# A change to a kernel

A Trainium2 kernel in Tile. Each change is traced through the code before it is run; then its result is given, and at the end why.

## The inputs

From the reference program:

~~~python
kernel_name = 'mk_adaln_ffn_d1_seqx_r4_7f282e'
_drawn_inputs = setup_inputs
def setup_inputs(seed: int=0):
    np.random.seed(seed)
    _w = jnp.asarray
    def _rec_inputs():
        import jax
        import jax.numpy as jnp
        _rk = jax.random.key(seed)
        x = -7.109e-05 + 0.9999 * jax.random.normal(jax.random.fold_in(_rk, 1), (32, 64, 1024), jnp.float32)
        _lenS = 64 - jax.random.randint(jax.random.fold_in(_rk, 7), (32,), 0, max(1, 64 // 4) + 1, jnp.int32)
        _lenS2 = 64 - jax.random.randint(jax.random.fold_in(_rk, 8), (32,), 0, max(1, 64 // 4) + 1, jnp.int32)
        itok_B_0_15 = jax.random.randint(jax.random.fold_in(_rk, 11), (32,), 0, 16, jnp.int32)
        return (x, itok_B_0_15)
    x, itok_B_0_15 = _rec_inputs()
    def _L0_cond_setup():
        import jax, jax.numpy as jnp
        import numpy as np
        B, C, T = (64, 64, 1024)
        S, D = (16, 64)
        key = jax.random.key(seed)
        k1, k2, k3 = jax.random.split(key, 3)
        x = jax.random.normal(k1, (B, C, T), dtype=jnp.float32)
        condition = jax.random.randint(k2, (B,), 0, S, dtype=jnp.int64)
        bound = float(np.sqrt(6.0 / C))
        weights = jax.random.uniform(k3, (S, C, D), dtype=jnp.float32, minval=-bound, maxval=bound)
        return {'x': x, 'condition': condition, 'weights': weights}
    _L0_cond_all = _L0_cond_setup()
    _L0_cond_in = {k: v for k, v in _L0_cond_all.items() if k in ('weights',)}
    del _L0_cond_all
    def _L0_ffn_setup():
        import jax, jax.numpy as jnp
        import numpy as np
        B, S, D, F = (4, 512, 1024, 4096)
        key = jax.random.key(seed)
        k = jax.random.split(key, 5)
        scale_in = 1.0 / np.sqrt(D)
        scale_out = 1.0 / np.sqrt(F)
        return {'input': jax.random.normal(k[0], (B, S, D), dtype=jnp.float32), 'inter_w': jax.random.normal(k[1], (D, F), dtype=jnp.float32) * scale_in, 'inter_b': jax.random.normal(k[2], (F,), dtype=jnp.float32) * 0.02, 'output_w': jax.random.normal(k[3], (F, D), dtype=jnp.float32) * scale_out, 'output_b': jax.random.normal(k[4], (D,), dtype=jnp.float32) * 0.02}
    _L0_ffn_all = _L0_ffn_setup()
    _L0_ffn_in = {k: v for k, v in _L0_ffn_all.items() if k in ('inter_w', 'inter_b', 'output_w', 'output_b')}
    del _L0_ffn_all
    return {'x': x, 'itok_B_0_15': itok_B_0_15, 'L0_cond_weights': _L0_cond_in['weights'], 'L0_ffn_inter_w': _L0_ffn_in['inter_w'], 'L0_ffn_inter_b': _L0_ffn_in['inter_b'], 'L0_ffn_output_w': _L0_ffn_in['output_w'], 'L0_ffn_output_b': _L0_ffn_in['output_b']}
def setup_inputs(seed=0):
    import zlib
    import numpy as np
    out = dict(_drawn_inputs(seed))
    spreads = {}
    factors = {'L0_ffn_inter_b': 5.585, 'L0_ffn_output_b': 3.976}
    for name, (base, spread) in spreads.items():
        noise = np.random.default_rng([zlib.crc32(name.encode()), seed]).standard_normal(out[name].shape)
        drawn = base * np.exp(spread * noise) if base else spread * noise
        out[name] = jnp.asarray(drawn.astype(out[name].dtype))
    for name, factor in factors.items():
        out[name] = (out[name] * factor).astype(out[name].dtype)
    return out
~~~

## The kernel

This version passes the check below. Parts that the changes do not touch are left out, as marked.

~~~python
from contextlib import ExitStack
import concourse.bass as bass
import concourse.tile as tile
from concourse import mybir
from concourse.bass import ts
from concourse._compat import with_exitstack
from concourse.masks import make_identity
F32 = mybir.dt.float32
I32 = mybir.dt.int32
AF = mybir.ActivationFunctionType
ALU = mybir.AluOpType
PSUM = bass.MemoryType.PSUM
DRAM = bass.MemoryType.DRAM
LEFT = {1: "11", 2: "12", 3: "s4", 4: "22", 5: "s1", 6: "s2", 7: "s3"}
RIGHT = {1: "11", 2: "21", 3: "22", 4: "t4", 5: "t1", 6: "t2", 7: "t3"}
OUTER = (1, 2, 6, 7, 4, 5, 3)
INNER = (
    (0, 1, "A", True, (0, 0)),
    (1, 2, "B", True, (0, 0)),
    (2, 5, "C", True, (1, 1)),
    (3, 6, "A", False, (0, 1)),
    (5, 3, "C", False, (0, 1)),
    (6, 7, "A", False, (1, 1)),
    (11, 4, "A", False, (1, 0)),
)
SUBS = ((0, 0), (0, 1), (1, 0), (1, 1))
STATE = {
    1: ((("X", None),), None),
    2: ((("D", "X"),), ("D", (0, 0))),
    6: ((("X", "X"),), None),
    7: ((("V", "X"),), None),
    4: ((("D", "V"),), ("D", (1, 0))),
    5: ((("V", "V"), ("X", "X")), ("V", (1, 1))),
    3: ((("X", "X"),), ("X", (0, 1))),
}
MID = (1, 2, 5, 6, 4, 7, 3)
MID_STATE = {
    1: (("X", None),),
    2: (("D", "X"),),
    5: (("Z", None),),
    6: (("X", "X"),),
    4: (("Y", "X"),),
    7: (("X", "Z"), ("Y", "Y")),
    3: (("Z", "Z"),),
# ... lines 45 to 50 stand in the diff
    tc: tile.TileContext,
    x: bass.AP,
    cond: bass.AP,
    cond_w: bass.AP,
    inter_w: bass.AP,
    inter_b: bass.AP,
    output_w: bass.AP,
    output_b: bass.AP,
    out: bass.AP,
):
    nc = tc.nc
    P = 128
    B, C, T = x.shape
    S, _, D = cond_w.shape
    F = inter_w.shape[1]
    assert 2 * C == P and 2 * D == P
    NR = B // 2
    NH = 2
    HR = NR // NH
    NK = T // P
    KQ = NK // 2
    W = 256
    NG = F // (8 * P)
    MAXP = 1024
    dram = ctx.enter_context(tc.tile_pool(name="dram", bufs=1, space=DRAM))
    YD = {"11": 0, "21": 1, "12": 2, "22": 3, "t1": 2, "t2": 4, "t3": 5, "t4": 6}
    y1_d = [dram.tile([P, KQ, 2 * W], F32, name=f"y1_d{n}") for n in range(7)]
    y1_t1 = dram.tile([P, KQ, 2 * W], F32, name="y1_t1")
    hs_d = {
        (n, A, Bo): dram.tile([P, NH, NG, 2, W], F32, name=f"hs_d{n}{A}{Bo}")
        for n in range(7) for A in range(2) for Bo in range(2)
    }
    w2_d = {
        (n, A): dram.tile([2, P, 2, NG, W], F32, name=f"w2_d{n}{A}")
        for n in range(7) for A in range(2)
    }
    HS = {"11": 0, "12": 1, "22": 2, "s1": 3, "s2": 4, "s3": 5, "s4": 6}
    WT = {"11": 0, "21": 1, "22": 2, "t1": 3, "t2": 4, "t3": 5, "t4": 6}
    x_rows = x.rearrange("(i j) c t -> i (j c) t", j=2)
    out_rows = out.rearrange("(i j) c t -> i (j c) t", j=2)
    w1_v = inter_w.rearrange("(k p) f -> p k f", p=P)
    w2_v = output_w.rearrange("(s A a u p) n -> a A s u p n", A=2, a=2, u=2, p=P)
    table = cond_w.rearrange("s c d -> (s c) d")
    const = ctx.enter_context(tc.tile_pool(name="const", bufs=1))
# ... lines 95 to 97 left out
    wsel_l = const.tile([P, NL, D], F32, name="wsel_l")
    wpool = ctx.enter_context(tc.tile_pool(name="w", bufs=6))
    cpool = ctx.enter_context(tc.tile_pool(name="c", bufs=14))
    left1 = ctx.enter_context(ExitStack())
    misc = left1.enter_context(tc.tile_pool(name="misc", bufs=2))
    w1i = left1.enter_context(tc.tile_pool(name="w1i", bufs=8))
    yq = ctx.enter_context(tc.tile_pool(name="yq", bufs=7, side="right"))
    right1 = ctx.enter_context(ExitStack())
    yia = right1.enter_context(tc.tile_pool(name="yia", bufs=3, side="right"))
    x0 = right1.enter_context(ExitStack())
    xpool = x0.enter_context(tc.tile_pool(name="x0", bufs=6, side="right"))
    early = x0.enter_context(tc.tile_pool(name="early", bufs=1, side="right"))
    cond_sb = early.tile([P, B], I32, name="cond_sb")
# ... lines 111 to 119 stand in the diff
    def run():
        for _, _, fn, args in sorted(steps, key=lambda e: e[:2]):
            fn(*args)
        steps.clear()
    def add(eng, o, a, b, sub=False):
        eng.tensor_tensor(o, a, b, ALU.subtract if sub else ALU.add)
    def cut(t):
        n = t.shape[1]
        step = min(n, max(1, MAXP // t.shape[2]))
        return [slice(i, i + step) for i in range(0, n, step)]
    def pool_add(o, a, b, sub=False):
# ... lines 131 to 140 stand in the diff
        e = {}
        v = nc.vector
        def one():
            e.update(get())
            e["p"] = to_psum(e["12"])
        def two():
            add(v, e["t3"], e["22"], e["p"], sub=True)
        def three():
            add(v, e["t1"], e["p"], e["11"], sub=True)
            e["p"] = to_psum(e["11"])
        def four():
            add(v, e["t2"], e["p"], e["t3"])
            e["p"] = to_psum(e["21"])
        def five():
            add(v, e["t4"], e["p"], e["t2"], sub=True)
        for j, f in enumerate((one, two, three, four, five)):
            at(time + j * gap, f)
    def blk(q, a, b):
        return q[:, 2 * a : 2 * a + 2, ts(b, W)]
    def lblk(q, a, b):
        return blk(q, b, a)
    def start_rows():
        nc.sync.dma_start(cond_sb, cond[None, :].to_broadcast([P, B]))
        cond_v = cond_sb.rearrange("p (i j) -> p j i", j=2)
        for j in range(2):
            half = slice(j * C, (j + 1) * C)
            nc.gpsimd.iota(row_c[half, :], [[0, NR]], channel_multiplier=1)
        for j in range(2):
            half = slice(j * C, (j + 1) * C)
            nc.vector.scalar_tensor_tensor(
                rows[half, :], cond_v[half, j, :], float(C), row_c[half, :],
                op0=ALU.mult, op1=ALU.add,
            )
    def wsel(i):
        return wsel_e[:, i, :] if i < NR - NL else wsel_l[:, i - (NR - NL), :]
    def gather(i):
        nc.gpsimd.indirect_dma_start(
            out=wsel(i),
            out_offset=None,
# ... lines 180 to 204 stand in the diff
        Y[a, n] = yq.tile([P, KQ, 2 * W], F32, tag="yq", name=f"y{n}_{a}")
        if n == "12":
# ... lines 207 to 216 stand in the diff
                nc.tensor.matmul(
                    out[j][:, k, :],
                    XT[i][half, ts(k, P)],
                    wsel(i)[half, :],
                    start=True,
                    stop=True,
                )
        PY[i] = out
    def mixed(i):
        a, r = divmod(i, HR)
        Bo, c = divmod(r, HR // 2)
        if a == 0:
            dests = [Y[0, f"{ko + 1}{Bo + 1}"][:, :, ts(c, P)] for ko in range(2)]
        else:
            if c % 2 == 0:
                YS[i // 2] = misc.tile([P, NK, 2 * P], F32, tag="m8", name=f"ys{i}")
            dests = [YS[i // 2][:, ts(ko, KQ), ts(c % 2, P)] for ko in range(2)]
        for ko in range(2):
            o = dests[ko].rearrange("p k (j d) -> p k j d", j=2)
            for j in range(2):
                v = PY[i][j][:, ts(ko, KQ), :]
                if ko == 0:
                    nc.scalar.copy(o[:, :, j, :], v)
                else:
                    nc.vector.tensor_copy(o[:, :, j, :], v)
    def load_later(i):
        t = misc.tile([P, 2, T], F32, tag="m8", name=f"xl{i}")
# ... lines 244 to 252 stand in the diff
            if j == 0:
                nc.scalar.copy(o, PY[i][j])
            else:
                nc.vector.tensor_copy(o, PY[i][j])
    def store_later(i):
        Bo, c = divmod(i - HR, HR // 2)
        for ko in range(2):
            nc.sync.dma_start(
                y1_d[YD[f"{ko + 1}{Bo + 1}"]][:, :, ts(c, P)], YS[i][:, ts(ko, KQ), :]
            )
    def store_y1(i):
        r = i - HR
        Bo, c = divmod(r, HR // 2)
        for ko in range(2):
            nc.sync.dma_start(
                y1_d[YD[f"{ko + 1}{Bo + 1}"]][:, :, ts(c // 2, 2 * P)],
                YS[i // 2][:, ts(ko, KQ), :],
# ... lines 270 to 281 stand in the diff
            n: blk(Y[0, n], a, b)
            for n in ("11", "12", "21", "22", "t1", "t2", "t3", "t4")
        }
    def load_piece(k, e):
        raw = misc.tile([P, 4, 2 * W], F32, tag="m8", name=f"yr{k}")
        for j, n in enumerate(("11", "12", "21", "22")):
            nc.sync.dma_start(raw[:, j, :], y1_d[YD[n]][:, k, :])
            e[n] = raw[:, j, :]
    def piece_targets(k, e):
        t = misc.tile([P, 4, 2 * W], F32, tag="m8", name=f"yt{k}")
        e["t1"] = e["12"]
        for j, n in enumerate(("t2", "t3", "t4")):
            e[n] = t[:, j, :]
        return e
    def store_piece(k, e):
        for n in ("t1", "t2", "t3", "t4"):
            d = y1_t1 if n == "t1" else y1_d[YD[n]]
            nc.sync.dma_start(d[:, k, :], e[n])
    def load_y1(n):
        new_y(1, n)
        d = y1_t1 if n == "12" else y1_d[YD[n]]
        nc.sync.dma_start(Y[1, n], d)
    YI = {}
    def inner_y(a, p):
# ... lines 306 to 317 stand in the diff
        }
        return YI[a, p]
    W1 = {}
    def load_w1(it, n):
        s = it % NG
        a, b = int(n[0]) - 1, int(n[1]) - 1
        t = wpool.tile([P, KQ, 4 * P], F32, tag="w", name=f"w{n}_{it}")
        nc.sync.dma_start(t, w1_v[:, ts(b, KQ), ts(2 * s + a, 4 * P)])
        W1[it, n] = t
    def outer_w1(it, n):
        l11, l12, l21, l22 = (W1[it, m] for m in ("11", "12", "21", "22"))
        if n in ("s3", "s2"):
            W1[it, n] = wpool.tile([P, KQ, 4 * P], F32, tag="w", name=f"w{n}_{it}")
        if n == "s3":
            pool_add(W1[it, n], l11, l21, sub=True)
        elif n == "s1":
            pool_add(l21, l21, l22)
            W1[it, n] = l21
        elif n == "s2":
            pool_add(W1[it, n], l21, l11, sub=True)
        else:
            pool_add(l12, l12, W1[it, "s2"], sub=True)
            W1[it, n] = l12
    WI = {}
    def inner_w1(it, p):
        q = W1[it, LEFT[p]]
        t = lambda n: w1i.tile([P, 2, W], F32, tag="w1i", name=f"w{n}_{it}_{p}")
        s1 = t("i1") if p in (1, 2, 6) else lblk(q, 1, 0)
        s3, s2, s4 = t("i3"), t("i2"), t("i4")
        if p in (1, 2, 6):
            pool_add(s1, lblk(q, 1, 0), lblk(q, 1, 1))
            pool_add(s2, s1, lblk(q, 0, 0), sub=True)
            pool_add(s4, lblk(q, 0, 1), s2, sub=True)
            pool_add(s3, lblk(q, 0, 0), lblk(q, 1, 0), sub=True)
        else:
            pool_add(s3, lblk(q, 0, 0), lblk(q, 1, 0), sub=True)
            pool_add(s1, lblk(q, 1, 0), lblk(q, 1, 1))
            pool_add(s2, s1, lblk(q, 0, 0), sub=True)
            pool_add(s4, lblk(q, 0, 1), s2, sub=True)
        WI[it, p] = {
            "11": lblk(q, 0, 0),
            "12": lblk(q, 0, 1),
            "22": lblk(q, 1, 1),
            "s1": s1,
            "s2": s2,
# ... lines 363 to 368 stand in the diff
    touched = set()
    def product(blkno, q, nm, mm, operands):
        _, p, bank, start, _ = q
        if start:
            accs[blkno, bank] = late["acc"].tile(
                [P, 2, W], F32, tag=bank, name=f"{nm}{bank}{blkno}"
            )
        mm(accs[blkno, bank], *operands(LEFT[p], RIGHT[p]), start)
    def read(blkno, key, q, nm):
        _, p, bank, _, sub = q
        acc = accs[blkno, bank]
        for tgt, src in STATE[key[1]][0]:
            first = (blkno, tgt, sub) not in touched
            touched.add((blkno, tgt, sub))
            if first and src != tgt:
                t = cpool.tile([P, 2, W], F32, tag="c", name=f"{nm}{tgt}{blkno}_{sub[0]}{sub[1]}")
                if src is None:
                    nc.scalar.copy(t, acc)
                else:
                    add(nc.vector, t, acc, state[src, sub])
                state[tgt, sub] = t
            else:
                t = state[tgt, sub]
                add(nc.vector, t, acc, t)
    def plan_block(base, unit, blkno, key, nm, mm, operands):
        last = {}
        for q in INNER:
# ... lines 396 to 401 stand in the diff
        return last
    def mm1(acc, lt, rt, start):
        for u in range(2):
            for k in range(2):
                nc.tensor.matmul(
                    acc[:, u, :],
                    lt[:, k, ts(u, P)],
                    rt[:, k, :],
                    start=start and u == 0 and k == 0,
                    stop=k == 1,
                    skip_group_check=True,
                )
    def mm3(acc, wl, hr, start):
        for k in range(NG):
            nc.tensor.matmul(
                acc, wl[:, k, :], hr[:, k, :], start=start and k == 0, stop=k == NG - 1,
                skip_group_check=True,
            )
    H = {}
    def gelu(it, fin, sub):
        s = it % NG
        t = state[fin[0], sub]
        H[it, fin, sub] = t
        for u in range(2):
            f = 8 * s + 4 * fin[1][0] + 2 * sub[0] + u
# ... lines 427 to 435 stand in the diff
        nc.sync.dma_start(hs_d[HS[n], A, Bo][:, a, s, :, :], H[it, fin, n])
    def hidden(base, it, fin):
        v = nc.vector
        subs = {"11": (0, 0), "12": (1, 0), "21": (0, 1), "22": (1, 1)}
        e = {}
        def get(n):
            H[it, fin, n] = e[n] = H[it, fin, subs[n]]
        def new(n):
            H[it, fin, n] = e[n] = cpool.tile(
                [P, 2, W], F32, tag="c", name=f"h{n}_{it}_{fin[1][0]}{fin[1][1]}"
            )
        def do_gelu(n):
            gelu(it, fin, subs[n])
            get(n)
        def a1():
            e["p"] = to_psum(e["21"])
        def a2():
            new("s3")
            add(v, e["s3"], e["11"], e["p"], sub=True)
        def a3():
            add(v, e["21"], e["p"], e["22"])
            H[it, fin, "s1"] = e["s1"] = e["21"]
            e["p"] = to_psum(e["11"])
        def a4():
            new("s2")
            add(v, e["s2"], e["s1"], e["p"], sub=True)
        def a5():
            e["p"] = to_psum(e["12"])
            new("s4")
        def a6():
            add(v, e["s4"], e["p"], e["s2"], sub=True)
# ... lines 467 to 472 stand in the diff
        at(base + 9.6, a3)
        at(base + 10.6, a4)
        at(base + 13.4, a5)
        at(base + 14.4, a6)
        for n, t in (
            ("11", 4.2), ("22", 9.2), ("s3", 10.5), ("s1", 11), ("s2", 12), ("12", 14.2), ("s4", 15.6),
        ):
            at(base + t, store_h, it, fin, n)
    def load_w2(piece, e):
        s, A, u = piece
        t = misc.tile([P, 2, 2, 2 * W], F32, tag="m8", name=f"w2p_{s}{A}{u}")
        for a in range(2):
            nc.sync.dma_start(
                t[:, a, :, :], w2_v[a, A, s, u].rearrange("p (b n) -> p b n", b=2)
# ... lines 487 to 490 left out
    def early_t1(piece, e):
        s, A, u = piece
# ... lines 493 to 495 left out
        if A == 0:
            v = e["raw"].rearrange("p a b (z n) -> p (a b) z n", z=2)
            pool_add(v[:, :, 1, :], v[:, :, 1, :], v[:, :, 0, :], sub=True)
    def w2_targets(piece, e):
        s, A, u = piece
        t = misc.tile([P, 4, 2 * W], F32, tag="m8", name=f"w2t_{s}{A}{u}")
        e["t1"] = e["12"]
        for j, n in enumerate(("t2", "t3", "t4")):
            e[n] = t[:, j, :]
        return e
    def store_w2(piece, e, names):
        s, A, u = piece
        for n in names:
            nc.sync.dma_start(
                w2_d[WT[n], A][:, :, u, s, :].rearrange("q p n -> p q n"),
                e[n].rearrange("p (q n) -> p q n", q=2),
            )
# ... lines 513 to 550 stand in the diff
    W_AT = {
        1: -5, "s3": -1.5, "s1": 1.2, 2: 4, "s2": 7, 6: 10, 7: 13, "s4": 18.2,
        4: 21, 5: 24, 3: 27,
    }
    W_LOAD = {"11": 13, "12": 27, "21": 34, "22": 41}
    w2_pieces = [(s, A, u) for s in range(NG) for A in range(2) for u in range(2)]
    for it in range(nit):
        a, s = divmod(it, NG)
        b0 = 49 * it
        if it > 0:
            for n, t in W_LOAD.items():
# ... lines 562 to 568 stand in the diff
                at(b0 + t, inner_w1, it, n)
        for o, p in enumerate(OUTER):
# ... lines 571 to 577 stand in the diff
                hidden(b, it, fin)
            if it == NG:
                at(b - 49 + 13, load_y1, Y_ORDER[o])
                right_sums(b - 49 + 20, lambda p=p: inner_y(1, p), gap=0.8)
        pieces = []
        if it == 1:
            for k in range(KQ):
                e = {}
                t = b0 + 5 + 10.8 * k
                at(t, load_piece, k, e)
                right_sums(t + 5, lambda k=k, e=e: piece_targets(k, e), gap=0.8)
                at(t + 10.5, store_piece, k, e)
        elif it >= 2:
            n = -(-len(w2_pieces) // (nit - 2))
            for j in range(n):
                i = (it - 2) * n + j
                if i < len(w2_pieces):
# ... lines 595 to 600 left out
                    right_sums(t, lambda pc=pc, e=e: w2_targets(pc, e), gap=0.8)
                    at(t + 5, store_w2, pc, e, ("t1", "t2", "t3", "t4"))
    end1 = 49 * nit
    at(end1 + 0.6, left1.close)
    at(end1 + 0.61, right1.close)
    def open2():
        def pool(name, bufs, **kw):
            return ctx.enter_context(
                tc.tile_pool(name=name, bufs=bufs, reuse_waits="tile", **kw)
            )
        late["wi2"] = pool("wi2", 6)
        late["hi2"] = pool("hi2", 5)
        late["c2"] = pool("c2", 16, side="right")
        late["xb"] = pool("xb", 4, side="right")
        k2 = pool("k2", 1, side="right")
        late["b2"] = k2.tile([P, T // P], F32, name="b2")
        late["ident"] = k2.tile([P, P], F32, name="ident")
    at(end1 + 0.62, open2)
    at(end1 + 9, lambda: nc.sync.dma_start(late["b2"], output_b.rearrange("(c p) -> p c", p=P)))
    at(end1 + 20, lambda: make_identity(nc, late["ident"]))
    HT, WM, HI2, WI2 = {}, {}, {}, {}
    BLK = {"11": (0, 0), "12": (0, 1), "21": (1, 0), "22": (1, 1)}
    def load_h(o, n, t):
        Bo, A = BLK[n]
        pool, tag = (wpool, "w") if (n, t) == ("21", 1) else (yq, "yq")
        h = pool.tile([P, NG, 2, W], F32, tag=tag, name=f"h{n}_{o}_{t}")
        nc.sync.dma_start(h, hs_d[HS[LEFT[OUTER[o]]], A, Bo][:, t])
        HT[o, n, t] = h
    def load_w(o, n):
        A, n1 = BLK["12" if n == "t1" else n]
        t = wpool.tile([P, 2, NG, W], F32, tag="w", name=f"v{n}_{o}")
        nc.sync.dma_start(t, w2_d[WT[RIGHT[OUTER[o]]], A][n1])
# ... lines 633 to 635 left out
    def mid_h(o, n, t):
        h = {m: HT.get((o, m, t)) for m in ("11", "12", "21", "22", "s1", "s2")}
        a, b, sub, dst = {
            "s1": ("21", "22", False, "21"),
            "s2": ("s1", "11", True, "11"),
            "s4": ("12", "s2", True, "12"),
        }[n]
        pool_add(flat(h[dst]), flat(h[a]), flat(h[b]), sub)
        HT[o, n, t] = h[dst]
    def mid_s3(time, o, t):
# ... lines 646 to 652 stand in the diff
        for k in range(NG):
            at(time + 0.8 * k, one, k)
            at(time + 0.8 * k + 0.6, two, k)
    def mid_w(o, n):
        w = {m: WM.get((o, m)) for m in ("11", "21", "22", "t1", "t2")}
        if n == "t2":
            dst = wpool.tile([P, 2, NG, W], F32, tag="w", name=f"v{n}_{o}")
            a, b = w["22"], w["t1"]
        else:
            a, b, dst = {
                "t3": (w["t2"], w["11"], w["11"]),
                "t4": (w["21"], w["t2"], w["21"]),
            }[n]
        pool_add(flat(dst), flat(a), flat(b), sub=True)
        WM[o, n] = dst
    def hin(o, q, n):
        m = LEFT[q]
        if n in ("11", "12"):
            return HT[o, m, 0][:, :, BLK[n][1], :]
        if n in ("s1", "22"):
            return HT[o, m, 1][:, :, int(n == "22"), :]
        return HI2[o, q, n]
    def win(o, q, n):
        m = RIGHT[q]
        if n in ("t2", "t3", "t4"):
            return WI2[o, q, n]
        r, c = BLK["12" if n == "t1" else n]
        return WM[o, m][:, r, :, ts(c, P)]
    def inner_w2(o, q):
        for n, a, b in (("t2", "22", "t1"), ("t3", "t2", "11"), ("t4", "21", "t2")):
            WI2[o, q, n] = late["wi2"].tile([P, NG, P], F32, tag="wi2", name=f"w{n}_{o}{q}")
            pool_add(WI2[o, q, n], win(o, q, a), win(o, q, b), sub=True)
    def inner_h2(time, o, q):
        e = {}
        half = lambda n, k: hin(o, q, n)[:, ts(k, 2), :]
        def new(n, k):
            if k == 0:
                HI2[o, q, n] = late["hi2"].tile([P, NG, W], F32, tag="hi2", name=f"h{n}_{o}{q}")
        def copy(n, k):
            e[n, k] = to_psum(half(n, k))
        def sub(n, a, b, k):
            new(n, k)
            add(nc.vector, half(n, k), half(a, k), e[b, k], sub=True)
        for k in range(2):
            t = time + 0.9 * k
            at(t, copy, "11", k)
            at(t + 0.6, sub, "s2", "s1", "11", k)
# ... lines 700 to 712 stand in the diff
            )[:, 0, :]
        mm3(acc3[o, i, bank], win(o, q, RIGHT[p]), hin(o, q, LEFT[p]), start)
    def pair(o, n, t):
        if (o, n, t) not in MS:
            pool, tag = (late["c2"], "c2") if OUTER[o] in (1, 7) else (cpool, "c")
            MS[o, n, t] = pool.tile([P, 2, W], F32, tag=tag, name=f"m{n}{o}{t}")
# ... lines 719 to 727 stand in the diff
            if first and src is None:
                nc.scalar.copy(m, acc)
            elif first:
# ... lines 731 to 763 stand in the diff
        n0 = n2 * 2 * W + blk[1] * W
# ... lines 765 to 785 stand in the diff
        ("22", 0): (-1.5, -5.5), ("22", 1): (5.5, -1.2),
    }
    W_LOAD2 = {"11": (-5, -36), "21": (-3.5, -22), "t1": (-2, -15), "22": (-0.5, -8)}
    POOL2 = (
        ("w", 0, -3, 0.7), ("w", 1, 1, 3), ("s1", 0, 3.2, 7.9), ("t2", 0, 5.9, 5.2),
        ("s1", 1, 8.6, 10.6), ("w", 2, 11.3, 13.3), ("s2", 0, 13.5, 15.5),
        ("s2", 1, 16.2, 18.2), ("w", 3, 18.9, 20.9), ("s4", 0, 21.1, 23.1),
# ... lines 793 to 832 stand in the diff
    "x",
    "itok_B_0_15",
    "L0_cond_weights",
    "L0_ffn_inter_w",
    "L0_ffn_inter_b",
    "L0_ffn_output_w",
    "L0_ffn_output_b",
]
_OUTS = [((32, 64, 1024), "float32")]
def kernel(**inputs):
# ... lines 843 to 849 left out
    for name in _INS:
        a = _np.ascontiguousarray(inputs[name])
        arrays[f"in_{name}_dram"] = a
        args.append(
            nc.dram_tensor(
                f"in_{name}_dram", a.shape, _mybir.dt.from_np(a.dtype), kind="ExternalInput"
            ).ap()
        )
    for i, (shape, dtype) in enumerate(_OUTS):
        dt = _mybir.dt.from_np(_np.dtype(dtype))
        args.append(nc.dram_tensor(f"out_{i}_dram", shape, dt, kind="ExternalOutput").ap())
# ... lines 861 to 865 left out
~~~

## The check

Each version is built for the chip and then run in the instruction-level simulator with its race detector on. The run must end, and the outputs must be finite and agree with the reference within bounds. A version can fail by a data race, a semaphore race, a deadlock, NaN or inf, wrong values, a read of memory that it has not written, or a refusal by the build. The simulator fills memory that was never written with NaN and refuses most reads of bytes that still belong to an earlier tile. Tile gives a tile its slot at its first write; tiles of one tag take their slots in the order in which the code first writes them, while other ready work may be reordered; a deadlock over slots is found when the kernel is built.

## Change 1, to the kernel above

~~~diff
--- before.py
+++ after.py
@@ -45,6 +45,11 @@
 }
 MID_DONE = {2: (("D", (0, 0)),), 7: (("X", (1, 1)), ("Y", (1, 0))), 3: (("Z", (0, 1)),)}
 MID_SUM = 6
+MID_END = (1, 2, 5, 6, 7, 4, 3)
+MID_STATE_END = {**MID_STATE, 7: (("E", "Z"), ("X", "X")), 4: (("X", "X"),)}
+MID_DONE_END = {
+    2: (("D", (0, 0)),), 7: (("E", (1, 1)),), 4: (("X", (1, 0)),), 3: (("Z", (0, 1)),),
+}
 @with_exitstack
 def kernel_body(
     ctx: ExitStack,
@@ -111,9 +116,8 @@
     row_c = early.tile([P, NR], I32, name="row_c")
     wsel_e = early.tile([P, NR - NL, D], F32, name="wsel_e")
     pst = ctx.enter_context(tc.tile_pool(name="pst", bufs=2, space=PSUM))
-    psx_ctx = ctx.enter_context(ExitStack())
-    psx = psx_ctx.enter_context(tc.tile_pool(name="psx", bufs=3, space=PSUM))
-    late = {}
+    acc_pool = ctx.enter_context(tc.tile_pool(name="psacc", bufs=2, space=PSUM))
+    late = {"acc": acc_pool}
     steps = []
     def at(time, fn, *args):
         steps.append((time, len(steps), fn, args))
@@ -131,10 +135,13 @@
         for c in cut(o):
             add(nc.gpsimd, o[:, c, :], a[:, c, :], b[:, c, :], sub)
     uid = [0]
-    def to_psum(src):
+    def to_psum(src, tag=None):
         uid[0] += 1
-        t = pst.tile([P, 2, W], F32, tag="t", name=f"t{uid[0]}")
-        t = t.rearrange("p k n -> p (k n)") if len(src.shape) == 2 else t
+        pool = late["acc"] if tag else pst
+        t = pool.tile([P, 2, W], F32, tag=tag or "t", name=f"t{uid[0]}")
+        if len(src.shape) == 2:
+            t = t.rearrange("p k n -> p (k n)")
+        t = t[:, : src.shape[1]]
         nc.scalar.copy(t, src)
         return t
     def right_sums(time, get, gap=0.5):
@@ -180,25 +187,30 @@
             in_=table,
             in_offset=bass.IndirectOffsetOnAxis(ap=rows[:, i : i + 1], axis=0),
         )
+    def first_rows(n):
+        _, idx = nc.values_load_multi_w_load_instructions(
+            cond[None, : 2 * n], engines=[mybir.EngineType.Activation],
+            min_val=0, max_val=S - 1,
+            skip_runtime_bounds_check_because="the reference indexes cond_w by it",
+        )
+        for i in range(n):
+            for j in range(2):
+                nc.scalar.dma_start(
+                    wsel(i)[j * C : (j + 1) * C, :],
+                    cond_w[bass.ds(idx[2 * i + j], 1), :, :].rearrange("s c d -> (s c) d"),
+                )
     XT = {}
-    FIRST = (2, 3, 6, 7, 0, 1, 4, 5)
+    NF = 2
+    FIRST = (0, 1, 2, 3, 6, 7, 4, 5)
     def load_x(i):
-        if i in FIRST[6:]:
-            if "x" not in XT:
-                XT["x"] = misc.tile([P, 2, T], F32, tag="m8", name="x0_m")
-            XT[i] = XT["x"][:, FIRST.index(i) - 6, :]
-        else:
-            XT[i] = xpool.tile([P, T], F32, tag="x0", name=f"x0_{i}")
+        XT[i] = xpool.tile([P, T], F32, tag="x0", name=f"x0_{i}")
         nc.sync.dma_start(XT[i], x_rows[i])
     def warm():
-        z = misc.tile([P, 3 * P], F32, tag="m8", name="zeros")
+        z = misc.tile([P, 2 * P], F32, tag="m8", name="zeros")
         nc.vector.memset(z, 0.0)
-        t = psx.tile([P, 2, NK, D], F32, tag="py", name="warm")
-        t = t.rearrange("p j k d -> p (j k d)")
-        for _ in range(24):
-            nc.tensor.matmul(
-                t[:, :W], z[:, :P], z[:, P:], start=True, stop=True
-            )
+        t = acc_pool.tile([P, 2, W], F32, tag="A", name="warm")
+        for _ in range(21):
+            nc.tensor.matmul(t[:, 0, :P], z[:, :P], z[:, P:], start=True, stop=True)
     Y = {}
     Y_ORDER = ("11", "21", "t2", "t3", "t4", "12", "22")
     def new_y(a, n):
@@ -207,10 +219,12 @@
             Y[a, "t1"] = Y[a, n]
     YS = {}
     PY = {}
-    def mix(i, out=None):
-        if out is None:
-            py = psx.tile([P, 2, NK, D], F32, tag="py", name=f"py{i}")
-            out = [py[:, j] for j in range(2)]
+    def mix(i, tag=None):
+        pool = acc_pool if tag else pst
+        tiles = [
+            pool.tile([P, 2, W], F32, tag=tag or "t", name=f"py{i}_{j}") for j in range(2)
+        ]
+        out = [t.rearrange("p a (k d) -> p (a k) d", d=D) for t in tiles]
         for k in range(NK):
             for j in range(2):
                 half = slice(j * C, (j + 1) * C)
@@ -244,9 +258,6 @@
         XT[i] = t[:, 0, :]
         YS[i] = t[:, 1, :].rearrange("p (k n) -> p k n", k=NK)
         nc.sync.dma_start(XT[i], x_rows[i])
-    def mix_later(i):
-        tiles = [pst.tile([P, 2, W], F32, tag="t", name=f"pl{i}_{j}") for j in range(2)]
-        mix(i, [t.rearrange("p a (k d) -> p (a k) d", d=D) for t in tiles])
     def mixed_later(i):
         for j in range(2):
             o = YS[i][:, :, ts(j, D)]
@@ -270,12 +281,8 @@
             )
     def end_mix():
         x0.close()
-        psx_ctx.close()
         late["yib"] = right1.enter_context(
             tc.tile_pool(name="yib", bufs=3, side="right", reuse_waits="tile")
-        )
-        late["acc"] = ctx.enter_context(
-            tc.tile_pool(name="psacc", bufs=2, space=PSUM, reuse_waits="tile")
         )
     def outer_y0(a, b):
         return lambda: {
@@ -306,12 +313,15 @@
         q = Y[a, RIGHT[p]]
         pool = yia if p in (1, 2) else late["yib"]
         t = lambda n: pool.tile([P, 2, W], F32, tag=f"yi{p}", name=f"y{n}_{a}_{p}")
+        t1 = blk(q, 0, 1)
+        if (a, p) == (0, 1):
+            t1 = cpool.tile([P, 2, W], F32, tag="c", name="yi1_0_1")
         YI[a, p] = {
             "11": blk(q, 0, 0),
             "21": blk(q, 1, 0),
             "22": blk(q, 1, 1),
             "12": blk(q, 0, 1),
-            "t1": blk(q, 0, 1),
+            "t1": t1,
             "t2": t("i2"),
             "t3": t("i3"),
             "t4": t("i4"),
@@ -363,6 +373,12 @@
             "s3": s3,
             "s4": s4,
         }
+    def y_block(a, p, r):
+        q = Y[a, RIGHT[p]]
+        return {"11": blk(q, 0, 0), "21": blk(q, 1, 0)}.get(r) if r in ("11", "21") else YI[a, p][r]
+    def w1_block(it, p, l):
+        q = W1[it, LEFT[p]]
+        return {"11": lblk(q, 0, 0), "12": lblk(q, 0, 1)}.get(l) if l in ("11", "12") else WI[it, p][l]
     LAST = 7 * NH * NG - 1
     state = {}
     accs = {}
@@ -396,6 +412,8 @@
             slot = q[0]
             if blkno == LAST and slot == 11:
                 slot = 7.5
+            if blkno == 0 and slot < 2:
+                slot += t0 - 2
             at(base + slot * unit, product, blkno, q, nm, mm, operands)
             at(base + (slot + 1) * unit, read, blkno, key, q, nm)
             last[q[4]] = base + (slot + 1) * unit
@@ -427,9 +445,12 @@
             nc.scalar.activation(
                 t[:, u, :], t[:, u, :], AF.Gelu_apprx_tanh, bias=b1[:, f : f + 1]
             )
+    S1 = {}
+    def inner_s1_copy(it, fin, sub):
+        S1[it, fin, sub] = to_psum(H[it, fin, sub][:, 1, :], "C")
     def inner_s1(it, fin, sub):
         t = H[it, fin, sub]
-        add(nc.vector, t[:, 0, :], t[:, 0, :], t[:, 1, :])
+        add(nc.vector, t[:, 0, :], S1[it, fin, sub], t[:, 0, :])
     def store_h(it, fin, n):
         a, s = divmod(it, NG)
         A, Bo = fin[1]
@@ -467,6 +488,7 @@
         for n, t in (("11", 2.9), ("21", 6.9), ("22", 7.9), ("12", 12.9)):
             at(base + t, do_gelu, n)
             if it >= NG:
+                at(base + t + 0.01, inner_s1_copy, it, fin, subs[n])
                 at(base + t + 0.45, inner_s1, it, fin, subs[n])
         at(base + 8.3, a1)
         at(base + 9.3, a2)
@@ -513,38 +535,39 @@
     at(-61, warm)
     at(-60, start_rows)
     order = FIRST + (8, 9)
-    for j, i in enumerate(order):
+    at(-60, first_rows, NF)
+    for j, i in enumerate(order[NF:]):
         at(-50 + 0.1 * j, gather, i)
     for n in Y_ORDER:
         at(-45, new_y, 0, n)
-    MIX = 1.15
-    t0 = -len(order) * MIX - 0.7
+    MIX = 1.06
+    t0 = 2 - (len(order) - NF) * MIX
+    M_AT = {i: t0 + (j - NF) * MIX - (2 if j < NF else 0) for j, i in enumerate(order)}
     for j, i in enumerate(order):
-        t = t0 + j * MIX
-        at(-40 + 0.1 * j if j < 8 else t0 + (j - 6) * MIX + 1.5, load_x, i)
-        at(t, mix, i)
-        at(t + MIX + 0.4, mixed, i)
-    at(t0 + 10 * MIX + 1, store_y1, 8)
-    at(-39.65, load_w1, 0, "11")
-    at(-38, load_w1, 0, "12")
-    at(t0 + 3 * MIX + 1.7, load_w1, 0, "21")
-    at(t0 + 3 * MIX + 1.8, load_w1, 0, "22")
+        t = M_AT[i]
+        at(-40 + 0.1 * j if j < 6 else M_AT[order[j - 6]] + MIX + 0.45, load_x, i)
+        at(t, mix, i, "CB"[j % 2])
+        at(t + MIX + 0.3, mixed, i)
+    at(t0 + 8 * MIX + 1, store_y1, 8)
+    at(-39.85, load_w1, 0, "11")
+    for j, n in enumerate(("12", "21", "22")):
+        at(M_AT[order[3]] + MIX + 0.5 + 0.1 * j, load_w1, 0, n)
     at(-1, lambda: nc.sync.dma_start(b1, inter_b.rearrange("(f p) -> p f", p=P)))
-    at(t0 + 10 * MIX + 0.42, end_mix)
-    ty = t0 + 4 * MIX + 1.5
-    right_sums(ty, outer_y0(0, 1))
-    right_sums(ty + 2.3, lambda: inner_y(0, 1))
-    for j, (n, b) in enumerate(((0, 0), (1, 0), (1, 1))):
-        right_sums(ty + 4.6 + 2.3 * j, outer_y0(n, b))
-    right_sums(ty + 11.5, lambda: inner_y(0, 2))
+    at(t0 + 8 * MIX + 0.42, end_mix)
+    right_sums(t0 + 2 * MIX + 0.5, lambda: inner_y(0, 1))
+    ty = t0 + 4 * MIX + 0.8
+    for j, (n, b) in enumerate(((0, 1), (1, 1), (0, 0))):
+        right_sums(ty + 2.3 * j, outer_y0(n, b))
+    right_sums(ty + 6.9, lambda: inner_y(0, 2))
+    right_sums(ty + 9.2, outer_y0(1, 0))
     for j, p in enumerate((6, 7, 4, 5, 3)):
-        right_sums(7 * (j + 2) - 4.5, lambda p=p: inner_y(0, p))
+        right_sums(7 * (j + 2) - (3.6 if p == 6 else 4.5), lambda p=p: inner_y(0, p))
     later = (11.6, 13.9, 21.8, 26.2, 33, 46.6)
     for j, t in enumerate(later):
         i = NR - NL + j
         at(7.5 + 3 * j, gather, i)
         at(max(t - 6, later[j - 2] + 3.3 if j > 1 else 2), load_later, i)
-        at(t, mix_later, i)
+        at(t, mix, i)
         at(t + 1.4, mixed_later, i)
         at(t + 3.2, store_later, i)
     nit = NH * NG
@@ -562,7 +585,7 @@
                 at(b0 - 49 + t, load_w1, it, n)
         for n, t in W_AT.items():
             if it == 0:
-                t = {1: -10, 2: -8, "s3": -4, "s1": -3}.get(n, t)
+                t = {1: -10, 2: -3.5, "s3": -3, "s1": -2}.get(n, t)
             if isinstance(n, str):
                 at(b0 + t, outer_w1, it, n)
             else:
@@ -571,7 +594,7 @@
             b = b0 + 7 * o
             plan_block(
                 b, 1, 7 * it + o, (it, p), "f", mm1,
-                lambda l, r, it=it, p=p, a=a: (WI[it, p][l], YI[a, p][r]),
+                lambda l, r, it=it, p=p, a=a: (w1_block(it, p, l), y_block(a, p, r)),
             )
             fin = STATE[p][1]
             if fin is not None:
@@ -646,7 +669,8 @@
         e = {}
         def one(k):
             if k == 0:
-                HT[o, "s3", t] = yq.tile([P, NG, 2, W], F32, tag="yq", name=f"hs3_{o}_{t}")
+                pool, tag = (wpool, "w") if (o, t) == (6, 1) else (yq, "yq")
+                HT[o, "s3", t] = pool.tile([P, NG, 2, W], F32, tag=tag, name=f"hs3_{o}_{t}")
             e[k] = to_psum(HT[o, "s2", t][:, k])
         def two(k):
             add(nc.vector, HT[o, "s3", t][:, k], HT[o, "22", t][:, k], e[k], sub=True)
@@ -700,13 +724,15 @@
             at(t + 1.1, copy, "s2", k)
             at(t + 1.9, sub, "s4", "12", "s2", k)
             at(t + 2.2, sub, "s3", "22", "s2", k)
+    def mids(o):
+        return MID_END if o == 6 else MID
     MS = {}
     OS = {}
     b2c = lambda n2, n1, n0: late["b2"][:, 4 * n2 + 2 * n1 + n0 : 4 * n2 + 2 * n1 + n0 + 1]
     acc3, seen = {}, set()
     def product3(o, i, r):
         _, p, bank, start, _ = r
-        q = MID[i]
+        q = mids(o)[i]
         if start:
             acc3[o, i, bank] = late["acc"].tile(
                 [P, 2, W], F32, tag=bank, name=f"z{bank}{o}{i}"
@@ -719,9 +745,9 @@
         return MS[o, n, t]
     def read3(o, i, r):
         _, _, bank, _, (t, n0) = r
-        q = MID[i]
+        q = mids(o)[i]
         acc = acc3[o, i, bank]
-        for tgt, src in MID_STATE[q]:
+        for tgt, src in (MID_STATE_END if o == 6 else MID_STATE)[q]:
             first = (o, i, tgt, t, n0) not in seen
             seen.add((o, i, tgt, t, n0))
             m = pair(o, tgt, t)[:, n0, :]
@@ -731,33 +757,52 @@
                 add(nc.vector, m, acc, MS[o, src, t][:, n0, :])
             else:
                 add(nc.vector, m, acc, m)
-    def mid_z(o, t):
-        add(nc.vector, MS[o, "Z", t], MS[o, "Z", t], MS[o, "X", t])
+    def add_copy(time, dst, src):
+        e = {}
+        def one():
+            e["p"] = to_psum(src(), "C")
+        def two():
+            add(nc.vector, dst(), e["p"], dst())
+        at(time, one)
+        at(time + 0.6, two)
+    def outer_copy(o, src, blk, t):
+        p = OUTER[o]
+        m = MS[o, src, t]
+        if p in (1, 7):
+            OS["XV"[p == 7], blk, t] = m
+        if p == 1:
+            return
+        if p in (6, 7, 3):
+            OS["p", o, blk, t] = to_psum(OS["X", blk, t] if p == 7 else m, "C")
+            return
+        ps = late["acc"].tile([P, 2, W], F32, tag="C", name=f"o{o}{blk[0]}{blk[1]}{t}")
+        n2 = STATE[p][1][1][1]
+        for n0 in range(2):
+            nc.scalar.activation(
+                ps[:, n0, :], m[:, n0, :], AF.Identity, bias=b2c(n2, blk[1], n0)
+            )
+        OS["p", o, blk, t] = ps
     def outer3(o, src, blk, t):
         p = OUTER[o]
-        m = MS[o, src, t]
-        x = OS.get(("X", blk, t))
         if p == 1:
-            OS["X", blk, t] = m
-        elif p == 6:
-            add(nc.vector, x, x, m)
-        elif p == 7:
-            add(nc.vector, m, m, x)
-            OS["V", blk, t] = m
+            return
+        m, ps = MS[o, src, t], OS["p", o, blk, t]
+        x, v = OS["X", blk, t], OS.get(("V", blk, t))
+        if p == 7:
+            add(nc.vector, m, ps, m)
+        elif p == 2:
+            add(nc.vector, m, ps, x)
+        elif p == 4:
+            add(nc.vector, m, ps, v)
         else:
-            y, dst = {
-                2: (x, m), 4: (OS.get(("V", blk, t)), m), 5: (OS.get(("V", blk, t)), "y"), 3: (x, "y"),
-            }[p]
-            dst = y if dst == "y" else dst
-            for n0 in range(2):
-                nc.vector.scalar_tensor_tensor(
-                    dst[:, n0, :], m[:, n0, :], b2c(STATE[p][1][1][1], blk[1], n0), y[:, n0, :],
-                    op0=ALU.add, op1=ALU.add,
-                )
-            OS["out", o, blk, t] = dst
             if p == 5:
-                add(nc.vector, x, x, m)
+                add(nc.vector, v, ps, v)
+            add(nc.vector, x, ps, x)
+        OS["out", o, blk, t] = {2: m, 4: m, 5: v, 3: x}.get(p)
+    def ends_in(o, blk, t):
+        OS["out", o, blk, t] = MS[o, "Z", t]
     XB = {}
+    ENDS = [(6, mb, t) for mb in ((1, 1), (1, 0), (0, 1)) for t in range(2)]
     def place(o, blk, t):
         sb, n2 = STATE[OUTER[o]][1][1]
         i0 = t * HR + blk[0] * (HR // 2) + sb * 2
@@ -765,21 +810,34 @@
         return slice(i0, i0 + 2), slice(n0, n0 + W)
     def load_xb(o, blk, t):
         r, c = place(o, blk, t)
-        x_t = late["xb"].tile([P, 2, W], F32, tag="xb", name=f"xb{o}_{blk[0]}{blk[1]}{t}")
+        if (o, blk, t) in ENDS:
+            k = ENDS.index((o, blk, t))
+            if k % 4 == 0:
+                XB["end", k] = yq.tile([P, 4, 2, W], F32, tag="yq", name=f"xe{k}")
+            x_t = XB["end", k - k % 4][:, k % 4]
+        else:
+            x_t = late["xb"].tile([P, 2, W], F32, tag="xb", name=f"xb{o}_{blk[0]}{blk[1]}{t}")
         nc.sync.dma_start(x_t, x_rows[r, :, c].rearrange("v p n -> p v n"))
         XB[o, blk, t] = x_t
-    def transpose(o, blk, t):
+    def transpose(o, blk, t, n0s=(0, 1)):
         d = OS["out", o, blk, t]
-        tp = late["acc"].tile([P, 2, W], F32, tag="BC"[t], name=f"tp{o}_{blk[0]}{blk[1]}{t}")
-        for n0 in range(2):
+        tp = late["acc"].tile(
+            [P, 2, W], F32, tag="B", name=f"tp{o}_{blk[0]}{blk[1]}{t}{n0s[0]}"
+        )
+        for n0 in n0s:
             for v in range(2):
                 nc.tensor.transpose(tp[:, v, ts(n0, P)], d[:, n0, ts(v, P)], late["ident"])
-        OS["tp", o, blk, t] = tp
-    def add_x(o, blk, t):
-        add(nc.vector, XB[o, blk, t], OS["tp", o, blk, t], XB[o, blk, t])
-    def store_out(o, blk, t):
+            OS["tp", o, blk, t, n0] = tp
+    def add_x(o, blk, t, n0s=(0, 1)):
+        c = slice(n0s[0] * P, (n0s[-1] + 1) * P)
+        x_t = XB[o, blk, t][:, :, c]
+        add(nc.vector, x_t, OS["tp", o, blk, t, n0s[0]][:, :, c], x_t)
+    def store_out(o, blk, t, n0s=(0, 1), eng=nc.sync):
         r, c = place(o, blk, t)
-        nc.sync.dma_start(out_rows[r, :, c].rearrange("v p n -> p v n"), XB[o, blk, t])
+        d = slice(n0s[0] * P, (n0s[-1] + 1) * P)
+        eng.dma_start(
+            out_rows[r, :, c][:, :, d].rearrange("v p n -> p v n"), XB[o, blk, t][:, :, d]
+        )
     H_LOAD = {
         ("11", 0): (-18, -36), ("11", 1): (-14, -29), ("12", 0): (-11, -12.5),
         ("12", 1): (-8, -11.5), ("21", 1): (-6, 0.8), ("21", 0): (-4, 0.7),
@@ -793,40 +851,74 @@
         ("t4", 0, 23.8, 25.8), ("w", 4, 26.5, 28.5), ("t3", 0, 28.7, 30.7),
         ("s4", 1, 31.4, 33), ("w", 5, 34.1, 35.3), ("w", 6, 37, 37.5),
     )
+    POOL2_END = POOL2[:9] + (
+        ("t3", 0, 21.1), ("w", 4, 23.8), ("t4", 0, 26), ("w", 5, 28.7), ("s4", 0, 30.9),
+        ("s4", 1, 33.6), ("w", 6, 36.3),
+    )
     for o in range(7):
         b = end1 + 49 * o
-        pick = lambda later, first: b + (first if o == 0 else later)
+        pick = lambda later, first=None: b + (first if o == 0 else later)
         for (n, t), tt in H_LOAD.items():
             at(pick(*tt), load_h, o, n, t)
         for n, tt in W_LOAD2.items():
             at(pick(*tt), load_w, o, n)
-        for n, k, *tt in POOL2:
+        for n, k, *tt in POOL2_END if o == 6 else POOL2:
             if n == "w":
-                at(pick(*tt), inner_w2, o, MID[k])
+                at(pick(*tt), inner_w2, o, mids(o)[k])
             elif n[0] == "t":
                 at(pick(*tt), mid_w, o, n)
             else:
                 at(pick(*tt), mid_h, o, n, k)
-        mid_s3(b + 24, o, 0)
-        mid_s3(b + 28, o, 1)
-        for i, q in enumerate(MID):
+        mid_s3(b + (18.9 if o == 6 else 24), o, 0)
+        mid_s3(b + (22.2 if o == 6 else 28), o, 1)
+        for i, q in enumerate(mids(o)):
             bq = b + 7 * i
             inner_h2(bq - 2.2 if (o, i) != (0, 0) else bq + 0.7, o, q)
-            for r in INNER:
+            rs = INNER
+            if (o, i) in ((6, 5), (6, 6)):
+                at(bq + 7.01, read3, o, i, (6, 7, "A", False, (1, 0)))
+                rs = INNER[:-1] + ((7, 4, "B", True, (1, 0)),)
+            for r in rs:
                 at(bq + r[0], product3, o, i, r)
                 at(bq + r[0] + 1, read3, o, i, r)
             if q == MID_SUM:
-                at(bq + 7.2, mid_z, o, 0)
-                at(bq + 12.2, mid_z, o, 1)
-            for j, (src, mb) in enumerate(MID_DONE.get(q, ())):
+                parts = ((0, slice(0, 2), 7.1), (1, slice(0, 2), 12.1))
+                if o == 6:
+                    parts = (parts[0], (1, slice(1, 2), 7.2), (1, slice(0, 1), 12.1))
+                for t, c, f in parts:
+                    add_copy(
+                        bq + f,
+                        lambda o=o, t=t, c=c: MS[o, "Z", t][:, c, :],
+                        lambda o=o, t=t, c=c: MS[o, "X", t][:, c, :],
+                    )
+            for j, (src, mb) in enumerate((MID_DONE_END if o == 6 else MID_DONE).get(q, ())):
                 for t in range(2):
-                    f = bq + (7.3, 12.4)[t] + j
-                    at(f, outer3, o, src, mb, t)
-                    if STATE[OUTER[o]][1] is not None:
-                        at(f - 1.8, load_xb, o, mb, t)
-                        at(f + 2, transpose, o, mb, t)
-                        at(f + 3, add_x, o, mb, t)
-                        at(f + 3.8, store_out, o, mb, t)
+                    if (o, i) == (6, 6):
+                        add_copy(
+                            bq + (1.2, 2.3)[t],
+                            lambda o=o, t=t: MS[o, "Z", t],
+                            lambda mb=mb, t=t: OS["X", mb, t],
+                        )
+                        at(bq + 4, ends_in, o, mb, t)
+                    f = bq + (7.1, 8.1 if (o, i) == (6, 5) else 12.2)[t] + j
+                    if (o, i) != (6, 6):
+                        at(f, outer_copy, o, src, mb, t)
+                        at(f + 0.7, outer3, o, src, mb, t)
+                    if STATE[OUTER[o]][1] is None:
+                        continue
+                    at(b + 33 if (o, mb, t) in ENDS else f - 1.8, load_xb, o, mb, t)
+                    if (o, i) == (6, 6):
+                        continue
+                    at(f + 2.2, transpose, o, mb, t)
+                    at(f + 3.2, add_x, o, mb, t)
+                    at(f + 4, store_out, o, mb, t)
+    e = end1 + 49 * 7
+    for t, n0s, time, eng in (
+        (0, (0, 1), 0.02, nc.sync), (1, (1,), 1.02, nc.scalar), (1, (0,), 2.02, nc.sync),
+    ):
+        at(e + time, transpose, 6, (0, 1), t, n0s)
+        at(e + time + 0.5, add_x, 6, (0, 1), t, n0s)
+        at(e + time + 0.6, store_out, 6, (0, 1), t, n0s, eng)
     with tc.manual_schedule():
         run()
 _INS = [
~~~

### Trace

1. The hunks, in diff order.
- MID_END, MID_STATE_END and MID_DONE_END: a second plan for the last outer product, o=6.
- Pools: psx is removed; psacc (tags A, B, C, 2 bufs) opens at the start beside pst (2 bufs).
- to_psum: takes a tag and trims its result to `src.shape[1]`.
- first_rows: ScalarE DMAs for wsel(0) and wsel(1), with indices loaded into registers. FIRST starts with 0, 1; load_x uses only xpool; warm uses tag A.
- mix: two one-bank tiles from tag C or B, or from pst. end_mix no longer opens psacc.
- inner_y: a new cpool tile as t1 for (0,1). y_block bypasses YI for "11" and "21", and w1_block bypasses WI for "11" and "12".
- plan_block: block 0's slots 0 and 1 move earlier by `t0 - 2`.
- inner_s1 goes through a C bank. The start schedule, W_AT at it=0 and the right_sums times change.
- Last phase: one hs3 tile moves to wpool; outer_copy, add_copy, ENDS, split transposes and stores, POOL2_END.

2. PSUM space. `[P, 2, W]` F32 is 2*256*4 = 2048 bytes, one bank. pst has 2 banks and psacc 3 tags * 2 = 6, so 8 in all. It fits exactly, and psx is gone.

3. Does mix put two row tiles in one bank? j=0 reads partitions 0-63 and j=1 reads 64-127, which are different row tiles. The Trainium skill's PSUM page warns that different row tiles writing one bank at once collide. `tiles = [pool.tile(...) for j in range(2)]` gives each j its own bank. The next pair of the same tag must wait for the readers in mixed.

4. to_psum shapes. A [P,2,W] source keeps both rows. The [P,256] source of inner_s1_copy is first flattened to 512 columns and then trimmed to 256. The [P,1,W] source of the o=6 sum leaves `t[:, :1]`. All match their consumers, and each VectorE add has a single PSUM input.

5. t1 for (0,1). inner_y(0,1) now runs before outer_y0(0,1), which still needs Y11's block (0,1) unchanged. Step `three` writes e["t1"], now the cpool tile, so Y11 keeps its data. The product reads t1 through YI. This one is sound.

6. Start times. `order` has 10 entries, NF=2 and MIX=1.06, so t0 = 2 - 8*1.06 = -6.48.
- M_AT for order[0], i=0: -6.48 - 2.12 - 2 = -10.60.
- M_AT for order[1], i=1: -6.48 - 1.06 - 2 = -9.54.
- M_AT for order[2], i=2: -6.48.
- M_AT for order[9], i=9: 0.94.
`at(t + MIX + 0.3, mixed, i)` puts mixed(0) at -9.24, mixed(1) at -8.18 and mixed(2) at -5.12.

7. Block 0's early products. `if blkno == 0 and slot < 2: slot += t0 - 2`, with base 0 and unit 1, gives slot 0 at -8.48 and slot 1 at -7.48. Are their operands written by then?
- Slot 0 is p=1, LEFT "11", RIGHT "11". w1_block gives lblk(W1[0,"11"],0,0), whose load is traced at -39.85. That side is written.
- y_block gives `blk(q, 0, 0)` of Y[0,"11"], which is k 0:2 and columns 0:256. mm1 reads `rt[:, k, :]`, all 256 columns.

8. Who writes those columns? NR=16, HR=8, HR//2=4. In mixed, i=0 gives Bo=0, c=0, columns 0:128; i=1 gives c=1, columns 128:256, through `Y[0, f"{ko + 1}{Bo + 1}"][:, :, ts(c, P)]`. No other step writes Y[0,"11"] columns 128:256. i=0 is traced at -9.24, before the product; i=1 is traced at -8.18, 0.30 after it.

9. Can dependency tracking repair this? `sorted(steps, key=lambda e: e[:2])` calls product at -8.48 before mixed(1). Dependencies come from access history in traced order, so the pair becomes a write after a read: the copy waits for the matmul. The matmul never waits for the copy. The slot exists, since mixed(0) wrote the tile first, so the access resolves to real bytes. Y tiles are the first use of the yq pool, hence columns 128:256 have never been written. The finding holds on every schedule.

10. Slot 1 at -7.48 reads blk(Y11,1,0), k 2:4, after mixed(1), and lblk(q,0,1). Both are written. Its B bank follows mixed(1), the reader of mix(1)'s B pair, and is read at -6.48, before mix(3) at -5.42. The C product at 2.0 follows mixed(8) at 1.24.

11. pst near 11.6. Moving p=6 puts right_sums at 10.4, 10.9, 11.4, 11.9 and 12.4, while mix(10) takes both pst slots at 11.6 and mixed_later frees them at 13.0. The copy of "21" at 11.9 then needs a slot held by a py tile. If ScalarE and VectorE kept traced order, the py0 copy would sit behind the "21" copy, and the py1 copy behind `five`, which needs "21": a cycle. Those py copies depend only on matmuls, so they are ready work that the scheduler may take first. Whether manual_schedule forbids that is not printed. Before the change these sums ended at 11.5, so the hazard is new. It is a possible deadlock.

12. Correction to the suspicion on py1: it waits for p11's reader `four`, a VectorE add with no tie to mix, so that wait alone is harmless. Only the "21" copy is at risk.

13. The C tag in the last phase. An accumulator lives from 2 to 6 of each block. S1 copies, outer_copy and add_copy each live about 0.4 to 0.7. For (6,6), copies at 1.1-1.8 and 1.2-1.8 end before the C product at 2, and the copy at 2.3-2.9 makes two live. It fits.

14. End transposes. The t=1 halves use separate B tiles and disjoint column slices `c`. `add_x` and `store_out` use the same range, so each half reads only what its own transposes wrote.

15. Weighing. The certain fault is block 0's first matmul reading half of its moving operand before any write. It would deliver NaN if the read were allowed. The pst cycle near 11.6 would be met earlier, at build, but only if per-engine order is fixed. The forecast is a read of never-written memory, with deadlock as the runner-up.

Verdict before the run: it reads memory that it has not written, or goes out of bounds (chance of passing: 8 in 100).

### Result

The version deadlocked.

~~~text
DeadlockException: Deadlock detected!
Tile t21_684 (needed by I-685, InstTensorCopy from kernel.py::145) is waiting for a slot of tag 't' of pool 'pst' (bufs=2); all of that tag's slots are held by py10_0_665, py10_1_666.
If the tiles on a line above must be live at the same time, raise bufs= for their tag or give some of them another tag.
  line 953, in kernel: with _tile.TileContext(nc) as tc:
~~~

## Trying a fix

Step 11 found this deadlock: `t21_684` is the "21" copy at 11.9, and `py10_0_665` and `py10_1_666` are `mix(10)`'s tiles, freed at 13.0. Restoring 4.5 for p=6 supplies the missing gap. Step 9's unwritten read is mended too, since this fault would have hidden it.

~~~diff
--- before.py
+++ after.py
@@ -414,5 +414,5 @@
                 slot = 7.5
             if blkno == 0 and slot < 2:
-                slot += t0 - 2
+                slot += t0 - 1.6
             at(base + slot * unit, product, blkno, q, nm, mm, operands)
             at(base + (slot + 1) * unit, read, blkno, key, q, nm)
@@ -562,5 +562,5 @@
     right_sums(ty + 9.2, outer_y0(1, 0))
     for j, p in enumerate((6, 7, 4, 5, 3)):
-        right_sums(7 * (j + 2) - (3.6 if p == 6 else 4.5), lambda p=p: inner_y(0, p))
+        right_sums(7 * (j + 2) - 4.5, lambda p=p: inner_y(0, p))
     later = (11.6, 13.9, 21.8, 26.2, 33, 46.6)
     for j, t in enumerate(later):
~~~

The p=6 copies and sums end at 11.5, before mix(10) at 11.6; at 9.5 only one pst tile of the preceding sums is live. Block 0's products move to -8.08 and -7.08, after mixed(1) at -8.18, and the B read at -6.08 still precedes mix(3) at -5.42. Left-out lines and the reworked last phase, with its shared C banks, carry the remaining risk of a fault that the deadlock hid. Chance of passing: 77 in 100.

The patched version passed the check.

The pass confirms that the patched order builds and that its outputs agree; it was not run on a chip. The patch cures the deadlock. It gives up the later start of the p=6 sums, which now overlap the end of `outer_y0(1, 0)`, and places block 0's two early products 0.4 later than the change did. Moving `mix(10)` past 12.4 is an alternative. The change to `slot` was never run alone, so its need rests on steps 7 to 9.

## Why change 1 failed

A first write waits for a slot, and here each read that would free one is queued behind that write or behind its consumer. The slot rule comes from the message, and the queue order from the time-sorted steps under `with tc.manual_schedule():`. Before the change the p=6 sums ended at 11.5, ahead of `mix(10)` at 11.6.

On VectorE, `five` at 12.4 reads the waiting copy and stands before the copy out of the second held bank at 13.0. That closes the cycle on both engines.

Steps 7 to 9 give the second fault's rule: a read traced before the write of its bytes gets no wait for that write. The old slots put no early product ahead of `mixed(1)`. No run showed this fault by itself.

On a chip. The build stops while the instructions are being ordered, so no program exists and nothing reaches a chip.

The trace in hindsight. Step 11 traced the cycle but set it aside: "Whether manual_schedule forbids that is not printed". The printed `with tc.manual_schedule():` around time-sorted steps was the cue to take each engine's order as fixed and to rank a build deadlock ahead of anything met at run time. No printed line says that this context keeps such an order, but the result fits it.

Step 12 rightly clears the second py tile's own wait for a slot, but drops the other half of step 11: the read that frees that tile sits behind `five`. Without that, VectorE could free a bank.

Steps 7 to 9 recount correctly: product at -8.48, `mixed(1)` at -8.18. The patched version puts the product at -8.08, behind that write.

To carry over. When a change moves work that shares the slots of a tag, list the tag's first writes and last reads in order on each engine. If each engine keeps its written order and every read that frees a slot stands behind the waiting write or behind a consumer of it, forecast a build deadlock ahead of any run-time fault.
